# A change to a kernel

A Trainium2 kernel in Tile for eight cores. Each change is traced through the code before it is run; then its result is given, and at the end why.

## The inputs

From the reference program:

~~~python
kernel_name = 'mk_hybrid_d1_jaxref_r8_ab27fc'
~~~

The reference program's inputs, by name, type and shape, before any split over the cores:

~~~text
L0_attn_a_x: bfloat16 [8, 512, 128]
L0_attn_a_W_in: bfloat16 [128, 256]
L0_attn_a_b_in: bfloat16 [256]
L0_attn_a_W_gate: bfloat16 [128, 256]
L0_attn_a_b_gate: bfloat16 [256]
L0_attn_a_conv_w: bfloat16 [256, 1, 4]
L0_attn_a_conv_b: bfloat16 [256]
L0_attn_a_A_log: bfloat16 [256, 16]
L0_attn_a_D_skip: bfloat16 [256]
L0_attn_a_W_delta: bfloat16 [256, 256]
L0_attn_a_b_delta: bfloat16 [256]
L0_attn_a_W_B: bfloat16 [256, 16]
L0_attn_a_W_C: bfloat16 [256, 16]
L0_attn_a_W_out: bfloat16 [256, 128]
L0_attn_a_b_out: bfloat16 [128]
L0_attn_b_w_qkv: bfloat16 [128, 384]
L0_attn_b_b_qkv: bfloat16 [384]
L0_attn_b_w_out: bfloat16 [128, 128]
L0_attn_b_b_out: bfloat16 [128]
L0_ffn_wg: bfloat16 [8, 128]
L0_ffn_bg: bfloat16 [8]
L0_ffn_Wgate: bfloat16 [8, 512, 128]
L0_ffn_Wup: bfloat16 [8, 512, 128]
L0_ffn_Wdown: bfloat16 [8, 128, 512]
~~~

## The kernel

This version passes the check below. Lines that stand in the diff are not repeated here, as marked.

~~~python
from contextlib import ExitStack
import numpy as np
import ml_dtypes
from concourse import mybir
F32, BF, HF = mybir.dt.float32, mybir.dt.bfloat16, mybir.dt.float16
AF = mybir.ActivationFunctionType
OP = mybir.AluOpType
AX = mybir.AxisListType
NEG = -1e30
# ... lines 10 to 16 stand in the diff
    i = np.arange(256)[None, :] - 64
    inside = (np.abs(i - j) <= 64) & (j % 32 != 0)
    win = np.where(inside, 0.0, NEG)
    bd = np.kron(np.eye(8), np.ones((16, 1)))
    sel = np.kron(np.ones((4, 1)), np.kron(np.eye(4), np.ones((8, 1))))
    hsel = np.kron(np.eye(16), np.ones((8, 1)))
    onehot = np.zeros((128, 16, 128))
    onehot[np.arange(16), np.arange(16)] = 1
    sthot = np.zeros((128, 2, 128))
    for t in range(2):
        for hh in range(8):
            sthot[8 * t + hh, t, 16 * hh : 16 * hh + 16] = 1
    full = np.zeros((128, 4, 512))
    for b in range(4):
        qi = np.arange(128)[:, None] + 128 * b
        kj = np.arange(512)[None, :]
        full[:, b] = np.where((kj % 32 == 0) | (np.abs(qi - kj) <= 64), 0.0, NEG)
    near = [eye, bd, sel, hsel, win, np.where(inside, 1.0, 0.0)]
    far = [onehot.reshape(128, 2048), sthot.reshape(128, 256), full.reshape(128, 2048)]
    return [np.concatenate(t, axis=1).astype(ml_dtypes.bfloat16) for t in (near, far)]
def kernel(tc, ins, outs):
    nc = tc.nc
    I = {k[3:]: v for k, v in ins.items()}
    V, S, G, T, SY = nc.vector, nc.scalar, nc.gpsimd, nc.tensor, nc.sync
    near_np, far_np = _consts()
    near_d = nc.inline_tensor(near_np, name="near")
    far_d = nc.inline_tensor(far_np, name="far")
    with (
        tc.sbuf_pool(name="w", bufs=1) as wp,
        tc.sbuf_pool(name="t", bufs=2) as tp,
        tc.psum_pool(name="ps", bufs=2) as pp,
        tc.psum_pool(name="pw", bufs=3) as pq_,
    ):
        mstack = ExitStack()
        mp = mstack.enter_context(tc.sbuf_pool(name="m", bufs=1))
        tm = mstack.enter_context(tc.sbuf_pool(name="tm", bufs=2))
        def ps(shape=(128, 512), dt=F32):
            return pp.tile(list(shape), dt, name="ps", tag="ps")
        def pw(shape=(128, 2, 512), dt=F32):
            return pq_.tile(list(shape), dt, name="pw", tag="pw")
        def col(h):
            return slice(256 * h, 256 * h + 256)
        x0 = wp.tile([128, 4, 128], BF, name="x0")
        SY.dma_start(out=x0[:], in_=I["attn_a_x"][0, :, :].rearrange("(b p) d -> p b d", p=128))
        near = wp.tile([128, near_np.shape[1]], BF, name="near")
        S.dma_start(out=near[:], in_=near_d[:, :])
        cuts = ((0, 128), (128, 136), (136, 140), (140, 156), (156, 412), (412, 668))
        identb, bd, sel, hsel, win, win01 = (near[:, a:b] for a, b in cuts)
        w_in = wp.tile([128, 256], BF, name="w_in")
        SY.dma_start(out=w_in[:], in_=I["attn_a_W_in"][:, :])
        vrow = wp.tile([10, 128], BF, name="vrow")
# ... lines 68 to 74 stand in the diff
        SY.dma_start(out=w_delta[:], in_=I["attn_a_W_delta"][:, :].rearrange("(k p) n -> p k n", p=128))
        w_bc = wp.tile([128, 2, 32], BF, name="w_bc")
        G.dma_start(out=w_bc[:, :, 0:16], in_=I["attn_a_W_B"][:, :].rearrange("(k p) n -> p k n", p=128))
# ... lines 78 to 89 stand in the diff
        SY.dma_start(out=row[:, 384:392], in_=I["ffn_bg"][:].rearrange("(o d) -> o d", o=1))
        vrow2 = wp.tile([10, 128], BF, name="vrow2")
        SY.dma_start(out=vrow2[0:2, :], in_=I["attn_b_b_qkv"][0:256].rearrange("(k p) -> k p", p=128))
        SY.dma_start(out=vrow2[2:10, :], in_=I["ffn_wg"][:, :])
        ba_out, bb_out, bv_row, bg_row, zrow = row[:, 0:128], row[:, 128:256], row[:, 256:384], row[:, 384:392], row[:, 512:1024]
        w_out = wp.tile([128, 2, 128], BF, name="w_out")
        SY.dma_start(out=w_out[:], in_=I["attn_a_W_out"][:, :].rearrange("(k p) n -> p k n", p=128))
        w_qkv = wp.tile([128, 384], BF, name="w_qkv")
        SY.dma_start(out=w_qkv[:], in_=I["attn_b_w_qkv"][:, :])
        w_o = wp.tile([128, 128], BF, name="w_o")
# ... lines 100 to 131 stand in the diff
        sg = mp.tile([128, 2, 512], HF, name="sg")
        delta = mp.tile([128, 2, 512], F32, name="delta")
# ... lines 134 to 149 stand in the diff
        V.tensor_copy(vec[:], p[:])
        b_in, conv_b, b_gate, b_delta, d_skip = (vec[:, 2 * k : 2 * k + 2] for k in range(5))
        for h in range(2):
            transposed(xn0, xT, h)
        for h in range(2):
            c = col(h)
            pz = ps((128, 2, 256))
            for dt in range(2):
                T.matmul(pz[:, dt, :], w_in[:, 128 * dt : 128 * dt + 128], xT[:, c], start=True, stop=True)
# ... lines 159 to 181 stand in the diff
                    for k in range(2):
                        T.matmul(pb[:, b, :], act[:, k, 256 * h + 128 * b : 256 * h + 128 * b + 128], w_bc[:, k, 0:16], start=k == 0, stop=k == 1)
                V.tensor_copy(Btok[:, 2 * h : 2 * h + 2, :], pb[:])
                pu = ps((128, 4, 128), HF)
                for dt in range(2):
# ... lines 187 to 334 stand in the diff
        wgT = wp.tile([128, 8], BF, name="wgT")
# ... lines 336 to 353 stand in the diff
        onehot = far[0:16, 0:2048].rearrange("p (h k) -> p h k", h=16)
        sthot = far[0:16, 2048:2304].rearrange("p (t k) -> p t k", t=2)
        maskfull = far[:, 2304:].rearrange("p (b k) -> p b k", b=4)
        SY.dma_start(out=far[:], in_=far_d[:, :])
        kst = ap.tile([128, 16, 16], HF, name="kst")
        G.memset(kst[:], 0.0)
        vaug = ap.tile([128, 4, 16, 9], BF, name="vaug")
        G.memset(vaug[:, :, :, 8:9], 1.0)
        vst = ap.tile([128, 2, 8, 9], BF, name="vst")
        for t in range(2):
            G.tensor_copy(vst[:, t, :, 8:9], bd.unsqueeze(2))
        bdf = ap.tile([128, 8], F32, name="bdf")
        G.tensor_copy(bdf[:], bd)
        self_ = ap.tile([128, 4], F32, name="self_")
        G.tensor_copy(self_[:], sel)
        onesf16 = ap.tile([16, 1], F32, name="onesf16")
        G.memset(onesf16[:], 1.0)
        xnb = ap.tile([128, 4, 128], HF, name="xnb")
        aT = ap.tile([128, 512], HF, name="aT")
        q = ap.tile([128, 512], HF, name="q")
        kb = ap.tile([128, 512], HF, name="kb")
        kr = ap.tile([128, 4, 512], HF, name="kr")
# ... lines 376 to 414 stand in the diff
                T.matmul(pn[:, m, :], hsel, sq[:, m, :], start=True, stop=True)
            mx2 = ap.tile([16, 2], F32, name="mx2")
            V.reduce_max(mx2[:], pn[:], axis=AX.X)
            big = ap.tile([16, 1], F32, name="big")
            V.tensor_tensor(out=big[:], in0=mx2[:, 0:1], in1=mx2[:, 1:2], op=OP.mult)
            V.tensor_scalar(out=big[:], in0=big[:], scalar1=LIMIT * LIMIT, scalar2=None, op0=OP.is_le)
            pf = ps((1, 1))
            T.matmul(pf[:], big[:], onesf16[:], start=True, stop=True)
            flag = ap.tile([1, 1], mybir.dt.int32, name="flag")
            V.tensor_copy(flag[:], pf[:])
            return flag
        qlo = [max(0, 128 * c - 64) for c in range(4)]
        qhi = [min(512, 128 * c + 192) for c in range(4)]
        on = ap.tile([128, 4, 16, 8], HF, name="on")
        oT = ap.tile([128, 512], HF, name="oT")
        pst = ap.tile([128, 2, 512], BF, name="pst")
        pt_all = ap.tile([128, 4, 16, 256], BF, name="pt_all")
        x3 = wp.tile([128, 4, 128], F32, name="x3")
        xTb2 = wp.tile([128, 512], HF, name="xTb2")
        wr2 = wp.tile([128, 4, 8], HF, name="wr2")
        xn2 = wp.tile([128, 4, 128], HF, name="xn2")
        def strided_scores(shift):
            pss = pw()
            for t in range(2):
                T.matmul(pss[:, t, :], kst[:, 8 * t : 8 * t + 8, :].rearrange("p h k -> p (h k)"), q[:], start=True, stop=shift is None, skip_group_check=True)
                if shift is not None:
                    T.matmul(pss[:, t, :], sthot[:, t, :], shift[:], start=False, stop=True, skip_group_check=True)
            S.activation(pst[:], pss[:], AF.Exp)
        def scores(c, shift):
            n = qhi[c] - qlo[c]
            mo = qlo[c] - (128 * c - 64)
            for g in range(4):
                pe = pw((128, 4, 256))
                if shift is not None:
                    for hf in range(2):
                        T.matmul(
                            pe[:, 2 * hf : 2 * hf + 2, :n], identb, win[:, mo : mo + n].unsqueeze(1).to_broadcast([128, 2, n]),
                            start=True, stop=False, skip_group_check=True,
                        )
                for r in range(4):
                    T.matmul(
                        pe[:, r, :n], kr[32 * g : 32 * g + 32, r, 128 * c : 128 * c + 128], q[32 * g : 32 * g + 32, qlo[c] : qhi[c]],
                        start=shift is None, stop=shift is None, skip_group_check=True,
                    )
# ... lines 459 to 468 stand in the diff
                T.matmul(
                    pO[:, 8 * t : 8 * t + 8, :].rearrange("p h i -> p (h i)"), pst[:, t, 128 * b : 128 * b + 128],
                    vst[:, t, :, :].rearrange("p h i -> p (h i)"), start=t == 0, stop=False, skip_group_check=True,
                )
            for h in range(16):
                o = 128 * b - qlo[b]
                T.matmul(pO[:, h, :], pt_all[:, b, h, o : o + 128], vaug[:, b, h, :], start=False, stop=False, skip_group_check=True)
                if b > 0:
                    o = 128 * b - qlo[b - 1]
                    T.matmul(pO[0:64, h, :], pt_all[:, b - 1, h, o : o + 64], vaug[:, b - 1, h, :], start=False, stop=False, skip_group_check=True)
                if b < 3:
                    T.matmul(pO[64:128, h, :], pt_all[:, b + 1, h, 0:64], vaug[:, b + 1, h, :], start=False, stop=h == 15, skip_group_check=True)
            rc = tp.tile([128, 16, 1], F32, name="rc")
            V.reciprocal(rc[:], pO[:, :, 8:9])
            V.tensor_tensor(out=on[:, b, :, :], in0=pO[:, :, 0:8], in1=rc[:].to_broadcast([128, 16, 8]), op=OP.mult)
        def attn_post(h):
            pt = ps((128, 2, 128), HF)
# ... lines 486 to 508 stand in the diff
                for g in range(4):
                    for r in range(4):
                        pm = ps()
                        T.matmul(pm[:], identb, maskfull[:, b, :], start=True, stop=False, skip_group_check=True)
                        T.matmul(
                            pm[:], q[32 * g : 32 * g + 32, 128 * b : 128 * b + 128], kr[32 * g : 32 * g + 32, r, :],
                            start=False, stop=True, skip_group_check=True,
                        )
                        V.reduce_max(mx[:, b, 4 * g + r : 4 * g + r + 1], pm[:], axis=AX.X)
            nm = ap.tile([128, 4, 16], BF, name="nm")
            V.tensor_scalar(out=nm[:], in0=mx[:], scalar1=-1.0, scalar2=None, op0=OP.mult)
            pt = ps((16, 4, 128), BF)
            for b in range(4):
                T.transpose(pt[:, b, :], nm[:, b, :], identb)
# ... lines 523 to 541 stand in the diff
            for h in range(2):
                cc.wait_inc(cc.sems[h], 16, acquire=[every[:, h, :, :]])
                for r in range(8):
                    (SY if r % 2 else S).dma_start(
# ... lines 546 to 548 stand in the diff
~~~

## The check

Each version is built for the chip and then run in the instruction-level simulator with its race detector on. The run must end, and the outputs must be finite and agree with the reference within bounds. A version can fail by a data race, a semaphore race, a deadlock, NaN or inf, wrong values, a read of memory that it has not written, or a refusal by the build. The simulator fills memory that was never written with NaN and refuses most reads of bytes that still belong to an earlier tile. Tile gives a tile its slot at its first write; tiles of one tag take their slots in the order in which the code first writes them, while other ready work may be reordered; a deadlock over slots is found when the kernel is built. The race detector takes semaphore waits and drains, with what follows from them, as order. Queue order serves between TensorE's matmuls and transposes, except in the row-tile case below; on another engine it does not order a compute instruction's write after an earlier compute instruction's read, whatever the distance. It also counts as data races, when nothing orders them, two engines on one PSUM bank and 32-partition quadrant, reads included; two matmuls from different row tiles of one tiling mode into one bank and quadrant; and two Pool instructions in which different Q7 cores both read or both write the same 16 partitions, the cores being counted from each operand's start partition. A wait on an engine's compute instruction covers its earlier compute instructions. Most reads of SBUF or PSUM bytes last written under another tensor's name are refused, padding included.

## Change 1, to the kernel above

~~~diff
--- before.py
+++ after.py
@@ -10,7 +10,8 @@
 SCALE = 8 ** -0.5
 LIMIT = 60.0
 def input_shard_spec():
-    return {"L0_attn_a_x": (("core_a", "core_b", "hbm"), None, None)}
+    every = (("core_a", "core_b", "hbm"), None, None)
+    return {k: every for k in ("L0_attn_a_x", "L0_ffn_Wgate", "L0_ffn_Wup", "L0_ffn_Wdown")}
 def _consts():
     eye = np.eye(128)
     j = np.arange(128)[:, None]
@@ -68,7 +69,7 @@
         for k, nm in enumerate(("b_in", "conv_b", "b_gate", "b_delta", "D_skip")):
             (SY, S)[k % 2].dma_start(out=vrow[2 * k : 2 * k + 2, :], in_=I["attn_a_" + nm][:].rearrange("(k p) -> k p", p=128))
         convw = wp.tile([128, 2, 4], BF, name="convw")
-        G.dma_start(out=convw[:], in_=I["attn_a_conv_w"][:, :, :].rearrange("(k p) o t -> p k (o t)", p=128))
+        S.dma_start(out=convw[:], in_=I["attn_a_conv_w"][:, :, :].rearrange("(k p) o t -> p k (o t)", p=128))
         w_gate = wp.tile([128, 256], BF, name="w_gate")
         SY.dma_start(out=w_gate[:], in_=I["attn_a_W_gate"][:, :])
         w_delta = wp.tile([128, 2, 256], BF, name="w_delta")
@@ -78,12 +79,12 @@
         alog = wp.tile([128, 2, 16], BF, name="alog")
         G.dma_start(out=alog[:], in_=I["attn_a_A_log"][:, :].rearrange("(k p) n -> p k n", p=128))
         G.dma_start(out=w_bc[:, :, 16:32], in_=I["attn_a_W_C"][:, :].rearrange("(k p) n -> p k n", p=128))
-        raw = mp.tile([128, 3, 8, 4, 128], BF, name="raw")
+        raw = mp.tile([128, 3, 4, 128], BF, name="raw")
         for m, nm in enumerate(("ffn_Wgate", "ffn_Wup")):
-            SY.dma_start(out=raw[:, m, :, :, :], in_=I[nm][:, :, :].rearrange("e (k p) d -> p e k d", p=128))
-        SY.dma_start(out=raw[:, 2, :, :, :].rearrange("p e k h -> p e (k h)"), in_=I["ffn_Wdown"][:, :, :].rearrange("e d h -> d e h"))
+            SY.dma_start(out=raw[:, m, :, :], in_=I[nm][0, :, :].rearrange("(k p) d -> p k d", p=128))
+        SY.dma_start(out=raw[:, 2, :, :].rearrange("p k h -> p (k h)"), in_=I["ffn_Wdown"][0, :, :])
         row = wp.tile([1, 1024], BF, name="row")
-        G.memset(row[:], 0.0)
+        V.memset(row[:], 0.0)
         SY.dma_start(out=row[:, 0:128], in_=I["attn_a_b_out"][:].rearrange("(o d) -> o d", o=1))
         SY.dma_start(out=row[:, 128:256], in_=I["attn_b_b_out"][:].rearrange("(o d) -> o d", o=1))
         SY.dma_start(out=row[:, 256:384], in_=I["attn_b_b_qkv"][256:384].rearrange("(o d) -> o d", o=1))
@@ -100,32 +101,45 @@
         SY.dma_start(out=w_o[:], in_=I["attn_b_w_out"][:, :])
         ones = wp.tile([1, 128], BF, name="ones")
         V.memset(ones[:], 1.0)
-        warm = wp.tile([1, 2], F32, name="warm")
-        V.memset(warm[:], 0.0)
-        S.activation(warm[:, 1:2], warm[:, 0:1], AF.Silu)
         neghalf = wp.tile([128, 4], F32, name="neghalf")
         G.memset(neghalf[:], -0.5)
         xz = mp.tile([128, 2, 516], HF, name="xz")
         G.memset(xz[:, :, 0:4], 0.0)
-        def layernorm(x, xn, h):
+        def ln_steps(x, xn, h):
             st = tp.tile([128, 2, 6], F32, name="st")
             mv = tp.tile([128, 2, 2], F32, name="mv")
             rs = tp.tile([128, 2], F32, name="rs")
             for b in range(2):
                 V.bn_stats(st[:, b, :], x[:, 2 * h + b, :])
+            for b in range(2):
                 V.bn_aggr(mv[:, b, :], st[:, b, :])
             V.tensor_scalar(out=rs[:], in0=mv[:, :, 1], scalar1=1e-5, scalar2=None, op0=OP.add)
             G.tensor_tensor(out=rs[:], in0=rs[:], in1=neghalf[:, 0:2], op=OP.pow)
+            yield
             for b in range(2):
                 V.tensor_scalar(
                     out=xn[:, 2 * h + b, :], in0=x[:, 2 * h + b, :], scalar1=mv[:, b, 0:1], scalar2=rs[:, b : b + 1],
                     op0=OP.subtract, op1=OP.mult,
                 )
-        def transposed(xn, o, h):
+            yield
+        def layernorm(x, xn, h):
+            for _ in ln_steps(x, xn, h):
+                pass
+        def turn_steps(xn, o, h):
             pt = ps((128, 2, 128), HF)
             for b in range(2):
                 T.transpose(pt[:, b, :], xn[:, 2 * h + b, :], identh[:])
             S.copy(o[:, col(h)], pt[:].rearrange("p b t -> p (b t)"))
+            yield
+        def transposed(xn, o, h):
+            for _ in turn_steps(xn, o, h):
+                pass
+        def steps(*gens):
+            for g in gens:
+                yield from g
+        def finish(g):
+            for _ in g:
+                pass
         xn0 = mp.tile([128, 4, 128], HF, name="xn0")
         xT = mp.tile([128, 512], HF, name="xT")
         act = mp.tile([128, 2, 512], HF, name="act")
@@ -134,16 +148,24 @@
         u = mp.tile([128, 2, 512], HF, name="u")
         uT = mp.tile([128, 2, 4, 128], HF, name="uT")
         Btok = mp.tile([128, 4, 16], HF, name="Btok")
+        warm = wp.tile([1, 2], F32, name="warm")
+        V.memset(warm[:], 0.0)
+        S.activation(warm[:, 1:2], warm[:, 0:1], AF.Exp)
+        negA = mp.tile([128, 2, 16], F32, name="negA")
+        load = S.activation(negA[:], alog[:], AF.Exp)
+        with tc.issue_after(load.ins):
+            S.activation(warm[:, 1:2], warm[:, 0:1], AF.Silu)
         identh = wp.tile([128, 128], HF, name="identh")
         V.tensor_copy(identh[:], identb)
         layernorm(x0, xn0, 0)
+        layernorm(x0, xn0, 1)
         convf = mp.tile([128, 2, 4], F32, name="convf")
         V.tensor_copy(convf[:], convw[:])
+        V.tensor_scalar(out=negA[:], in0=negA[:], scalar1=-1.0, scalar2=None, op0=OP.mult)
         dgw = mp.tile([128, 2, 5, 128], BF, name="dgw")
         for dt in range(2):
             for k in range(4):
-                V.tensor_scalar(out=dgw[:, dt, k, :], in0=identb, scalar1=convf[:, dt, k : k + 1], scalar2=None, op0=OP.mult)
-        layernorm(x0, xn0, 1)
+                G.tensor_scalar(out=dgw[:, dt, k, :], in0=identb, scalar1=convf[:, dt, k : k + 1], scalar2=None, op0=OP.mult)
         p = ps((128, 10), BF)
         T.transpose(p[:], vrow[:], identb[:10, :10])
         vec = wp.tile([128, 10], F32, name="vec")
@@ -159,23 +181,19 @@
             xc = slice(4 + 256 * h, 260 + 256 * h)
             V.tensor_scalar(out=xz[:, 0, xc], in0=pz[:, 0, :], scalar1=b_in[:, 0:1], scalar2=None, op0=OP.add)
             S.activation(xz[:, 1, xc], pz[:, 1, :], AF.Identity, bias=b_in[:, 1:2])
-            pg = pw()
-            for dt in range(2):
-                T.matmul(pg[:, dt, 0:256], w_gate[:, 128 * dt : 128 * dt + 128], xT[:, c], start=True, stop=True)
-            pc = pw()
+            pc = [pw((128, 256)), pw((128, 256))]
             for dt in range(2):
                 for k in range(4):
-                    T.matmul(pc[:, dt, 0:256], dgw[:, dt, k, :], xz[:, dt, 1 + k + 256 * h : 257 + k + 256 * h], start=k == 0, stop=k == 3)
-                S.activation(sg[:, dt, c], pg[:, dt, 0:256], AF.Silu, bias=b_gate[:, dt : dt + 1])
-                last_silu = S.activation(act[:, dt, c], pc[:, dt, 0:256], AF.Silu, bias=conv_b[:, dt : dt + 1])
+                    T.matmul(pc[dt][:], dgw[:, dt, k, :], xz[:, dt, 1 + k + 256 * h : 257 + k + 256 * h], start=k == 0, stop=k == 3)
+                last_silu = S.activation(act[:, dt, c], pc[dt][:], AF.Silu, bias=conv_b[:, dt : dt + 1])
         with tc.issue_after(last_silu.ins):
             for h in range(2):
                 c = col(h)
-                pd = pw()
+                pd = [pw((128, 256)), ps((128, 256))]
                 for dt in range(2):
                     for k in range(2):
-                        T.matmul(pd[:, dt, 0:256], w_delta[:, k, 128 * dt : 128 * dt + 128], act[:, k, c], start=k == 0, stop=k == 1)
-                    last_soft = S.activation(delta[:, dt, c], pd[:, dt, 0:256], AF.Softplus, bias=b_delta[:, dt : dt + 1])
+                        T.matmul(pd[dt][:], w_delta[:, k, 128 * dt : 128 * dt + 128], act[:, k, c], start=k == 0, stop=k == 1)
+                    last_soft = S.activation(delta[:, dt, c], pd[dt][:], AF.Softplus, bias=b_delta[:, dt : dt + 1])
                     V.tensor_tensor(out=u[:, dt, c], in0=delta[:, dt, c], in1=act[:, dt, c], op=OP.mult)
                 pb = ps((128, 2, 16))
                 for b in range(2):
@@ -187,148 +205,35 @@
                     for b in range(2):
                         T.transpose(pu[:, 2 * dt + b, :], u[:, dt, 256 * h + 128 * b : 256 * h + 128 * b + 128], identh[:])
                 V.tensor_copy(uT[:, :, 2 * h : 2 * h + 2, :], pu[:].rearrange("p (a b) t -> p a b t", a=2))
-        negA = mp.tile([128, 2, 16], F32, name="negA")
+        xg = mp.tile([128, 2, 512], HF, name="xg")
         with tc.issue_after(last_soft.ins):
-            S.activation(negA[:], alog[:], AF.Exp)
-        V.tensor_scalar(out=negA[:], in0=negA[:], scalar1=-1.0, scalar2=None, op0=OP.mult)
+            for dt in range(2):
+                pg = pw((128, 512))
+                T.matmul(pg[:], w_gate[:, 128 * dt : 128 * dt + 128], xT[:], start=True, stop=True)
+                S.activation(xg[:, dt, :], pg[:], AF.Identity, bias=b_gate[:, dt : dt + 1])
         for dt in range(2):
             V.tensor_scalar(out=dgw[:, dt, 4, :], in0=identb, scalar1=d_skip[:, dt : dt + 1], scalar2=None, op0=OP.mult)
-        wts = wp.tile([128, 3, 8, 4, 128], BF, name="wts")
-        wgt, wut, wdt = (wts[:, m, :, :, :] for m in range(3))
-        def turn_weights(g):
-            m, e = g // 8, g % 8
+        wts = wp.tile([128, 8, 3, 4, 128], BF, name="wts")
+        wgt, wut, wdt = (wts[:, :, m, :, :] for m in range(3))
+        mine = mp.tile([128, 3, 4, 128], BF, name="mine")
+        for m in range(3):
             pt = ps((128, 4, 128), BF)
             for k in range(4):
-                T.transpose(pt[:, k, :], raw[:, m, e, k, :], identb)
-            S.copy(wts[:, m, e, :, :].rearrange("p k d -> p (k d)"), pt[:].rearrange("p k d -> p (k d)"))
-        dAs = [mp.tile([128, 2, 256], F32, name=f"dA{k}") for k in range(4)]
+                T.transpose(pt[:, k, :], raw[:, m, k, :], identb)
+            V.tensor_copy(mine[:, m, :, :], pt[:])
+        with tc.collective(replica_groups=[list(range(8))], shared_outs=[wts[:]], sems=1) as cc:
+            cc.remote_dma_broadcast_einops(
+                wts[:].rearrange("p e m k d -> p e (m k d)"), mine[:].rearrange("p m k d -> p (m k d)"),
+                remote_sem=cc.sems[0], repeat="R p f -> S p R f",
+            )
+            cc.wait_inc(cc.sems[0], 16, acquire=[wts[:]])
+        dAs = [mp.tile([128, 2, 512], F32, name=f"dA{k}") for k in range(4)]
         for d in dAs:
             G.memset(d[:, :, 0:1], 0.0)
-        carry = mp.tile([128, 2, 16], F32, name="carry")
         x1 = wp.tile([128, 4, 128], F32, name="x1")
         def bias_rows(po, brow):
             n = po.shape[1] * po.shape[2]
             T.matmul(po[:].rearrange("p b d -> p (b d)"), ones[:], brow, start=True, stop=False, skip_group_check=True)
-        def scan(hf):
-            c = col(hf)
-            yacc = pw((128, 2, 256))
-            for dt in range(2):
-                T.matmul(yacc[:, dt, :], dgw[:, dt, 4, :], act[:, dt, c], start=dt == 0, stop=False, skip_group_check=True)
-            for n in range(16):
-                dgB = tm.tile([128, 2, 128], HF, name="dgB", bufs=4)
-                G.tensor_tensor(
-                    out=dgB[:],
-                    in0=identb.unsqueeze(1).to_broadcast([128, 2, 128]),
-                    in1=Btok[:, 2 * hf : 2 * hf + 2, n : n + 1].to_broadcast([128, 2, 128]),
-                    op=OP.mult,
-                )
-                if hf == 0:
-                    dA = dAs[n % 4]
-                else:
-                    dA = tm.tile([128, 2, 256], F32, name="dAt", bufs=4)
-                o = 1 - hf
-                for dt in range(2):
-                    last = S.activation(dA[:, dt, o:], delta[:, dt, 256 * hf + o : 256 * hf + 256], AF.Exp, scale=negA[:, dt, n : n + 1])
-                pB = pw((128, 2, 256))
-                for dt in range(2):
-                    for b in range(2):
-                        T.matmul(pB[:, dt, 128 * b : 128 * b + 128], uT[:, dt, 2 * hf + b, :], dgB[:, b, :], start=True, stop=True)
-                h = tm.tile([128, 2, 256], HF, name="h", bufs=4)
-                if hf == 0:
-                    V.tensor_tensor_scan(
-                        h[:].rearrange("p a t -> p (a t)"), dA[:].rearrange("p a t -> p (a t)"), pB[:].rearrange("p a t -> p (a t)"),
-                        0.0, OP.mult, OP.add,
-                    )
-                    V.tensor_copy(carry[:, :, n : n + 1], h[:, :, 255:256])
-                else:
-                    for dt in range(2):
-                        V.tensor_tensor_scan(h[:, dt, :], dA[:, dt, :], pB[:, dt, :], carry[:, dt, n : n + 1], OP.mult, OP.add)
-                pC = ps((128, 256))
-                for k in range(2):
-                    T.matmul(pC[:], w_bc[:, k, 16 + n : 17 + n].to_broadcast([128, 128]), act[:, k, c], start=k == 0, stop=k == 1)
-                cbn = tm.tile([128, 256], HF, name="cbn", bufs=4)
-                S.copy(cbn[:], pC[:])
-                hc = tm.tile([128, 2, 256], HF, name="hc", bufs=4)
-                for dt, eng in ((0, V), (1, G)):
-                    eng.tensor_tensor(out=hc[:, dt, :], in0=h[:, dt, :], in1=cbn[:], op=OP.mult)
-                T.matmul(
-                    yacc[:].rearrange("p a t -> p (a t)"), identh[:], hc[:].rearrange("p a t -> p (a t)"),
-                    start=False, stop=n == 15, skip_group_check=True,
-                )
-                if hf == 0:
-                    turn_weights(n)
-                elif n < 8:
-                    turn_weights(16 + n)
-            return yacc, last
-        def scan_out(hf, yacc):
-            c = col(hf)
-            gated = tm.tile([128, 2, 256], HF, name="gated")
-            V.tensor_tensor(out=gated[:], in0=yacc[:], in1=sg[:, :, c], op=OP.mult)
-            po = ps((128, 2, 128))
-            bias_rows(po, ba_out.unsqueeze(1).to_broadcast([1, 2, 128]))
-            for b in range(2):
-                for k in range(2):
-                    T.matmul(po[:, b, :], gated[:, k, 128 * b : 128 * b + 128], w_out[:, k, :], start=False, stop=k == 1, skip_group_check=True)
-            V.tensor_tensor(out=x1[:, 2 * hf : 2 * hf + 2, :], in0=po[:], in1=x0[:, 2 * hf : 2 * hf + 2, :], op=OP.add)
-        def ffn_pre(x, h, xTb, wr, xn):
-            layernorm(x, xn, h)
-            transposed(xn, xTb, h)
-            pl = ps((128, 2, 8))
-            for b in range(2):
-                T.matmul(pl[:, b, :], xTb[:, 256 * h + 128 * b : 256 * h + 128 * b + 128], wgT[:], start=b == 0, stop=False, skip_group_check=True)
-                T.matmul(pl[:, b, :], ones[:], bg_row, start=False, stop=True, skip_group_check=True)
-            lg = tp.tile([128, 2, 8], F32, name="lg")
-            V.tensor_copy(lg[:], pl[:])
-            m8 = tp.tile([128, 2, 8], F32, name="m8")
-            for b in range(2):
-                V.max(m8[:, b, :], lg[:, b, :])
-            dm = tp.tile([128, 2, 1], F32, name="dm")
-            V.tensor_tensor(out=dm[:], in0=m8[:, :, 0:1], in1=m8[:, :, 1:2], op=OP.subtract)
-            th = tp.tile([128, 2, 1], F32, name="th")
-            S.activation(th[:], dm[:], AF.Tanh, scale=0.5)
-            ga = tp.tile([128, 2, 8], F32, name="ga")
-            gb = tp.tile([128, 2, 8], F32, name="gb")
-            for b in range(2):
-                V.tensor_scalar(out=ga[:, b, :], in0=lg[:, b, :], scalar1=m8[:, b, 1:2], scalar2=0.5, op0=OP.is_ge, op1=OP.mult)
-                V.scalar_tensor_tensor(out=gb[:, b, :], in0=lg[:, b, :], scalar=m8[:, b, 0:1], in1=ga[:, b, :], op0=OP.is_ge, op1=OP.subtract)
-            for b in range(2):
-                V.scalar_tensor_tensor(
-                    out=wr[:, 2 * h + b, :], in0=gb[:, b, :], scalar=th[:, b, :], in1=ga[:, b, :], op0=OP.mult, op1=OP.add
-                )
-        def ffn_body(x, xo, h, xTb, wr):
-            c = col(h)
-            pa = ps((128, 2, 128))
-            bias_rows(pa, zrow[:, 0:256])
-            for e in range(8):
-                pwe = ps((128, 256))
-                for b in range(2):
-                    T.matmul(pwe[:, 128 * b : 128 * b + 128], wr[:, 2 * h + b, e : e + 1].to_broadcast([128, 128]), identh[:], start=True, stop=True)
-                xe = tp.tile([128, 256], HF, name="xe", bufs=4)
-                if e < 2:
-                    V.tensor_tensor(out=xe[:], in0=pwe[:], in1=xTb[:, c], op=OP.mult)
-                else:
-                    wbe = tp.tile([128, 256], HF, name="wbe", bufs=3)
-                    S.copy(wbe[:], pwe[:])
-                    G.tensor_tensor(out=xe[:], in0=wbe[:], in1=xTb[:, c], op=OP.mult)
-                pg = pw((128, 4, 256))
-                for k in range(4):
-                    T.matmul(pg[:, k, :], wgt[:, e, k, :], xTb[:, c], start=True, stop=True)
-                pu = pw((128, 4, 256))
-                for k in range(4):
-                    T.matmul(pu[:, k, :], wut[:, e, k, :], xe[:], start=True, stop=True)
-                sl = tp.tile([128, 4, 256], HF, name="sl", bufs=3)
-                last = S.activation(sl[:], pg[:], AF.Silu)
-                hh = tp.tile([128, 4, 256], HF, name="hh", bufs=3)
-                V.tensor_tensor(out=hh[:], in0=pu[:], in1=sl[:], op=OP.mult)
-                for k in range(4):
-                    for b in range(2):
-                        T.matmul(
-                            pa[:, b, :], hh[:, k, 128 * b : 128 * b + 128], wdt[:, e, k, :],
-                            start=False, stop=(e == 7 and k == 3), skip_group_check=True,
-                        )
-            V.tensor_tensor(out=xo, in0=pa[:], in1=x[:, 2 * h : 2 * h + 2, :], op=OP.add)
-            return last
-        yacc, _ = scan(0)
         p = ps((128, 10), BF)
         T.transpose(p[:], vrow2[:], identb[:10, :10])
         vec2 = wp.tile([128, 2], F32, name="vec2")
@@ -336,18 +241,163 @@
         V.tensor_copy(vec2[:], p[:, 0:2])
         V.tensor_copy(wgT[:], p[:, 2:10])
         bq, bk = vec2[:, 0:1], vec2[:, 1:2]
+        manual = ExitStack()
+        EN = mybir.EngineType
+        manual.enter_context(tc.manual_schedule(engines={EN.PE, EN.Activation, EN.DVE, EN.Pool}))
+        yacc = pw()
+        for dt in range(2):
+            T.matmul(yacc[:, dt, :], dgw[:, dt, 4, :], act[:, dt, :], start=True, stop=False)
+        dgBs, pBs, hcs = {}, {}, {}
+        def prep(n):
+            dgBs[n] = tm.tile([128, 4, 128], HF, name="dgB", bufs=3)
+            G.tensor_tensor(
+                out=dgBs[n][:], in0=identb.unsqueeze(1).to_broadcast([128, 4, 128]),
+                in1=Btok[:, :, n : n + 1].to_broadcast([128, 4, 128]), op=OP.mult,
+            )
+        def inputs(n):
+            for dt in range(2):
+                S.activation(dAs[n % 4][:, dt, 1:512], delta[:, dt, 1:512], AF.Exp, scale=negA[:, dt, n : n + 1])
+            pBs[n] = pw()
+            for dt in range(2):
+                for b in range(4):
+                    T.matmul(pBs[n][:, dt, 128 * b : 128 * b + 128], uT[:, dt, b, :], dgBs[n][:, b, :], start=True, stop=True)
+        def gather(n):
+            for dt in range(2):
+                T.matmul(yacc[:, dt, :], identh[:], hcs[n][:, dt, :], start=False, stop=n == 15)
+        prep(0)
+        prep(1)
+        inputs(0)
+        for n in range(16):
+            if n + 2 < 16:
+                prep(n + 2)
+            if n + 1 < 16:
+                inputs(n + 1)
+            pC = ps()
+            for k in range(2):
+                T.matmul(pC[:], w_bc[:, k, 16 + n : 17 + n].to_broadcast([128, 128]), act[:, k, :], start=k == 0, stop=k == 1)
+            cbn = tm.tile([128, 512], HF, name="cbn", bufs=3)
+            S.copy(cbn[:], pC[:])
+            h = tm.tile([128, 2, 512], HF, name="h", bufs=3)
+            V.tensor_tensor_scan(
+                h[:].rearrange("p a t -> p (a t)"), dAs[n % 4][:].rearrange("p a t -> p (a t)"), pBs[n][:].rearrange("p a t -> p (a t)"),
+                0.0, OP.mult, OP.add,
+            )
+            hcs[n] = tm.tile([128, 2, 512], HF, name="hc", bufs=3)
+            for dt, eng in ((0, V), (1, G if n < 15 else V)):
+                eng.tensor_tensor(out=hcs[n][:, dt, :], in0=h[:, dt, :], in1=cbn[:], op=OP.mult)
+            if n > 0:
+                gather(n - 1)
+        for dt in range(2):
+            S.activation(sg[:, dt, :], xg[:, dt, :], AF.Silu)
+        gather(15)
+        def scan_out(h):
+            c = col(h)
+            gated = tm.tile([128, 2, 256], HF, name="gated")
+            V.tensor_tensor(out=gated[:], in0=yacc[:, :, c], in1=sg[:, :, c], op=OP.mult)
+            yield
+            po = ps((128, 2, 128))
+            bias_rows(po, ba_out.unsqueeze(1).to_broadcast([1, 2, 128]))
+            for b in range(2):
+                for k in range(2):
+                    T.matmul(po[:, b, :], gated[:, k, 128 * b : 128 * b + 128], w_out[:, k, :], start=False, stop=k == 1, skip_group_check=True)
+            V.tensor_tensor(out=x1[:, 2 * h : 2 * h + 2, :], in0=po[:], in1=x0[:, 2 * h : 2 * h + 2, :], op=OP.add)
+        def ffn_pre(x, h, xTb, wr, xn):
+            yield from ln_steps(x, xn, h)
+            yield from turn_steps(xn, xTb, h)
+            pl = ps((128, 2, 8))
+            for b in range(2):
+                T.matmul(pl[:, b, :], xTb[:, 256 * h + 128 * b : 256 * h + 128 * b + 128], wgT[:], start=b == 0, stop=False, skip_group_check=True)
+                T.matmul(pl[:, b, :], ones[:], bg_row, start=False, stop=True, skip_group_check=True)
+            lg = tp.tile([128, 2, 8], F32, name="lg")
+            V.tensor_copy(lg[:], pl[:])
+            m8 = tp.tile([128, 2, 8], F32, name="m8")
+            for b in range(2):
+                V.max(m8[:, b, :], lg[:, b, :])
+            dm = tp.tile([128, 2, 1], F32, name="dm")
+            V.tensor_tensor(out=dm[:], in0=m8[:, :, 0:1], in1=m8[:, :, 1:2], op=OP.subtract)
+            th = tp.tile([128, 2, 1], F32, name="th")
+            ga = tp.tile([128, 2, 8], F32, name="ga")
+            gb = tp.tile([128, 2, 8], F32, name="gb")
+            for b in range(2):
+                V.tensor_scalar(out=ga[:, b, :], in0=lg[:, b, :], scalar1=m8[:, b, 1:2], scalar2=0.5, op0=OP.is_ge, op1=OP.mult)
+                if b == 0:
+                    S.activation(th[:], dm[:], AF.Tanh, scale=0.5)
+                V.scalar_tensor_tensor(out=gb[:, b, :], in0=lg[:, b, :], scalar=m8[:, b, 0:1], in1=ga[:, b, :], op0=OP.is_ge, op1=OP.subtract)
+            yield
+            for b in range(2):
+                V.scalar_tensor_tensor(
+                    out=wr[:, 2 * h + b, :], in0=gb[:, b, :], scalar=th[:, b, :], in1=ga[:, b, :], op0=OP.mult, op1=OP.add
+                )
+            yield
+        def ffn_body(x, xo, h, xTb, wr, first=(), side=()):
+            c = col(h)
+            first, side = iter(first), iter(side)
+            pa = None
+            xes, pgs, sls, hhs = {}, {}, {}, {}
+            def weigh(e):
+                pwe = ps((128, 256))
+                for b in range(2):
+                    T.matmul(pwe[:, 128 * b : 128 * b + 128], wr[:, 2 * h + b, e : e + 1].to_broadcast([128, 128]), identh[:], start=True, stop=True)
+                xes[e] = tp.tile([128, 256], HF, name="xe", bufs=4)
+                if e < 2:
+                    V.tensor_tensor(out=xes[e][:], in0=pwe[:], in1=xTb[:, c], op=OP.mult)
+                else:
+                    wbe = tp.tile([128, 256], HF, name="wbe", bufs=3)
+                    S.copy(wbe[:], pwe[:])
+                    G.tensor_tensor(out=xes[e][:], in0=wbe[:], in1=xTb[:, c], op=OP.mult)
+            def gate(e):
+                pg = pw((128, 4, 256))
+                for k in range(4):
+                    T.matmul(pg[:, k, :], wgt[:, e, k, :], xTb[:, c], start=True, stop=True)
+                sls[e] = tp.tile([128, 4, 256], HF, name="sl", bufs=3)
+                S.activation(sls[e][:], pg[:], AF.Silu)
+            def up(e):
+                pu = pw((128, 4, 256))
+                for k in range(4):
+                    T.matmul(pu[:, k, :], wut[:, e, k, :], xes[e][:], start=True, stop=True)
+                hhs[e] = tp.tile([128, 4, 256], HF, name="hh", bufs=3)
+                V.tensor_tensor(out=hhs[e][:], in0=pu[:], in1=sls[e][:], op=OP.mult)
+            def down(e):
+                for k in range(4):
+                    for b in range(2):
+                        T.matmul(
+                            pa[:, b, :], hhs[e][:, k, 128 * b : 128 * b + 128], wdt[:, e, k, :],
+                            start=False, stop=(e == 7 and k == 3), skip_group_check=True,
+                        )
+            gate(0)
+            next(first, None)
+            gate(1)
+            finish(first)
+            weigh(0)
+            weigh(1)
+            for e in range(8):
+                if 0 < e < 7:
+                    gate(e + 1)
+                up(e)
+                if e == 0:
+                    pa = ps((128, 2, 128))
+                    bias_rows(pa, zrow[:, 0:256])
+                if e + 2 < 8:
+                    weigh(e + 2)
+                next(side, None)
+                if e > 0:
+                    down(e - 1)
+                next(side, None)
+            down(7)
+            finish(side)
+            V.tensor_tensor(out=xo, in0=pa[:], in1=x[:, 2 * h : 2 * h + 2, :], op=OP.add)
         xTb1 = wp.tile([128, 512], HF, name="xTb1")
         wr1 = wp.tile([128, 4, 8], HF, name="wr1")
         xn1 = wp.tile([128, 4, 128], HF, name="xn1")
         x2 = wp.tile([128, 4, 128], F32, name="x2")
-        scan_out(0, yacc)
-        ffn_pre(x1, 0, xTb1, wr1, xn1)
-        yacc, last_exp = scan(1)
-        scan_out(1, yacc)
-        ffn_pre(x1, 1, xTb1, wr1, xn1)
-        with tc.issue_after(last_exp.ins):
-            ffn_body(x1, x2[:, 0:2, :], 0, xTb1, wr1)
-        mstack.close()
+        c0, c1 = (steps(scan_out(h), ffn_pre(x1, h, xTb1, wr1, xn1)) for h in range(2))
+        next(c0)
+        next(c1)
+        next(c0)
+        next(c0)
+        next(c1)
+        next(c0)
+        ffn_body(x1, x2[:, 0:2, :], 0, xTb1, wr1, first=c0, side=c1)
         astack = ExitStack()
         ap = astack.enter_context(tc.sbuf_pool(name="a", bufs=1))
         far = ap.tile([128, far_np.shape[1]], BF, name="far")
@@ -376,39 +426,39 @@
         sq = ap.tile([128, 2, 512], BF, name="sq")
         def attn_pre(h):
             c = col(h)
-            layernorm(x2, xnb, h)
-            transposed(xnb, aT, h)
+            yield from ln_steps(x2, xnb, h)
+            yield from turn_steps(xnb, aT, h)
             pqk = ps((128, 2, 256))
-            for m in range(2):
+            for m in (1, 0):
                 T.matmul(pqk[:, m, :], w_qkv[:, 128 * m : 128 * m + 128], aT[:, c], start=True, stop=True)
             S.activation(kb[:, c], pqk[:, 1, :], AF.Identity, bias=bk)
             V.tensor_scalar(out=q[:, c], in0=pqk[:, 0, :], scalar1=bq, scalar2=SCALE, op0=OP.add, op1=OP.mult)
+            pv = ps((128, 2, 128))
+            bias_rows(pv, bv_row.unsqueeze(1).to_broadcast([1, 2, 128]))
+            for b in range(2):
+                T.matmul(pv[:, b, :], aT[:, 256 * h + 128 * b : 256 * h + 128 * b + 128], w_qkv[:, 256:384], start=False, stop=True, skip_group_check=True)
             for r in range(4):
                 (G if h == 0 else V).tensor_scalar(out=kr[:, r, c], in0=kb[:, c], scalar1=self_[:, r : r + 1], scalar2=None, op0=OP.mult)
+            V.tensor_copy(vaug[:, 2 * h : 2 * h + 2, :, 0:8], pv[:].rearrange("p c (h i) -> p c h i", i=8))
+            yield
             for g in range(4):
                 G.tensor_copy(kst[32 * g : 32 * g + 32, 4 * g : 4 * g + 4, 8 * h : 8 * h + 8], kr[32 * g : 32 * g + 32, :, 256 * h : 256 * h + 256 : 32])
-            pv = ps((128, 2, 128))
-            bias_rows(pv, bv_row.unsqueeze(1).to_broadcast([1, 2, 128]))
-            for b in range(2):
-                T.matmul(pv[:, b, :], aT[:, 256 * h + 128 * b : 256 * h + 128 * b + 128], w_qkv[:, 256:384], start=False, stop=True, skip_group_check=True)
-            V.tensor_copy(vaug[:, 2 * h : 2 * h + 2, :, 0:8], pv[:].rearrange("p c (h i) -> p c h i", i=8))
             G.tensor_tensor(out=sq[:, 0, c], in0=q[:, c], in1=q[:, c], op=OP.mult)
             G.tensor_tensor(out=sq[:, 1, c], in0=kb[:, c], in1=kb[:, c], op=OP.mult)
-        attn_pre(0)
-        last_silu = ffn_body(x1, x2[:, 2:4, :], 1, xTb1, wr1)
-        attn_pre(1)
-        pvs = ps((128, 128))
-        T.matmul(pvs[:], ones[:], bv_row, start=True, stop=False)
-        aTst = ap.tile([128, 8, 16], HF, name="aTst")
-        V.tensor_copy(aTst[:], aT[:, 0:512:32].unsqueeze(1).to_broadcast([128, 8, 16]))
-        T.matmul(pvs[:], aTst[:].rearrange("p a b -> p (a b)"), w_qkv[:, 256:384], start=False, stop=True)
-        for t in range(2):
-            V.tensor_tensor(
-                out=vst[:, t, :, 0:8],
-                in0=pvs[:, 64 * t : 64 * t + 64].rearrange("p (h i) -> p h i", i=8),
-                in1=bdf[:].unsqueeze(2).to_broadcast([128, 8, 8]),
-                op=OP.mult,
-            )
+            yield
+        def strided_values():
+            pvs = ps((128, 128))
+            T.matmul(pvs[:], ones[:], bv_row, start=True, stop=False)
+            aTst = ap.tile([128, 8, 16], HF, name="aTst")
+            V.tensor_copy(aTst[:], aT[:, 0:512:32].unsqueeze(1).to_broadcast([128, 8, 16]))
+            T.matmul(pvs[:], aTst[:].rearrange("p a b -> p (a b)"), w_qkv[:, 256:384], start=False, stop=True)
+            for t in range(2):
+                V.tensor_tensor(
+                    out=vst[:, t, :, 0:8],
+                    in0=pvs[:, 64 * t : 64 * t + 64].rearrange("p (h i) -> p h i", i=8),
+                    in1=bdf[:].unsqueeze(2).to_broadcast([128, 8, 8]),
+                    op=OP.mult,
+                )
         def largest():
             pn = pw((16, 2, 512))
             for m in range(2):
@@ -459,10 +509,10 @@
                     if shift is not None:
                         T.matmul(pe[:, r, :n], onehot[:, 4 * g + r, :], shift[:, qlo[c] : qhi[c]], start=False, stop=True, skip_group_check=True)
                 pt = pt_all[:, c, 4 * g : 4 * g + 4, :n]
-                last = S.activation(pt, pe[:, :, :n], AF.Exp)
+                S.activation(pt, pe[:, :, :n], AF.Exp)
                 if shift is None:
                     V.tensor_tensor(out=pt, in0=pt, in1=win01[:, mo : mo + n].unsqueeze(1).to_broadcast([128, 4, n]), op=OP.mult)
-            return last
+                yield
         def values(b):
             pO = ps((128, 16, 9))
             for t in range(2):
@@ -486,23 +536,35 @@
             for b in range(2):
                 T.transpose(pt[:, b, :], on[:, 2 * h + b, :, :].rearrange("p h i -> p (h i)"), identh[:])
             V.tensor_copy(oT[:, col(h)], pt[:].rearrange("p b t -> p (b t)"))
+            yield
             po = ps((128, 2, 128))
             bias_rows(po, bb_out.unsqueeze(1).to_broadcast([1, 2, 128]))
             for b in range(2):
                 T.matmul(po[:, b, :], oT[:, 256 * h + 128 * b : 256 * h + 128 * b + 128], w_o[:], start=False, stop=True, skip_group_check=True)
             V.tensor_tensor(out=x3[:, 2 * h : 2 * h + 2, :], in0=po[:], in1=x2[:, 2 * h : 2 * h + 2, :], op=OP.add)
-            ffn_pre(x3, h, xTb2, wr2, xn2)
-        def attend(shift):
-            scores(0, shift)
+            yield from ffn_pre(x3, h, xTb2, wr2, xn2)
+        def attend(shift, before=()):
+            before = iter(before)
+            for _ in scores(0, shift):
+                next(before, None)
+                next(before, None)
+            finish(before)
+            if shift is None:
+                strided_values()
             strided_scores(shift)
-            scores(1, shift)
+            finish(scores(1, shift))
             values(0)
-            scores(2, shift)
+            finish(scores(2, shift))
             values(1)
-            attn_post(0)
-            scores(3, shift)
+            post = attn_post(0)
+            for _ in scores(3, shift):
+                next(post, None)
+                next(post, None)
             values(2)
+            next(post, None)
+            next(post, None)
             values(3)
+            finish(post)
         def true_max():
             mx = ap.tile([128, 4, 16], F32, name="mx")
             for b in range(4):
@@ -523,19 +585,18 @@
             shift = ap.tile([16, 512], BF, name="shift")
             V.tensor_copy(shift[:], pt[:].rearrange("p b t -> p (b t)"))
             return shift
-        with tc.issue_after(last_silu.ins):
-            attend(None)
-            flag = largest()
+        ffn_body(x1, x2[:, 2:4, :], 1, xTb1, wr1, side=attn_pre(0))
+        attend(None, before=attn_pre(1))
+        flag = largest()
         safe_heads = nc.values_load(flag[0:1, 0:1], min_val=0, max_val=16)
         with tc.If(safe_heads < 16):
             attend(true_max())
-        attn_post(1)
-        astack.close()
+        post = attn_post(1)
         every = wp.tile([128, 2, 8, 256], BF, name="every")
         x4 = wp.tile([128, 4, 128], BF, name="x4")
         with tc.collective(replica_groups=[list(range(8))], shared_outs=[every[:]], sems=2) as cc:
             for h in range(2):
-                ffn_body(x3, x4[:, 2 * h : 2 * h + 2, :], h, xTb2, wr2)
+                ffn_body(x3, x4[:, 2 * h : 2 * h + 2, :], h, xTb2, wr2, side=post if h == 0 else ())
                 cc.remote_dma_broadcast_einops(
                     every[:, h, :, :], x4[:, 2 * h : 2 * h + 2, :].rearrange("p b d -> p (b d)"), remote_sem=cc.sems[h], repeat="R p f -> S p R f"
                 )
@@ -546,3 +607,6 @@
                         out=outs[0][r, 256 * h : 256 * h + 256, :].rearrange("(b p) d -> p b d", p=128),
                         in_=every[:, h, r, :].rearrange("p (b d) -> p b d", b=2),
                     )
+        manual.close()
+        astack.close()
+        mstack.close()
~~~

### Trace

1. Hunks in order.
- `input_shard_spec` also shards the three expert weights on axis 0.
- `convw` loads on the S queue.
- `raw` shrinks to [128,3,4,128]; loads take index 0. The `row` memset goes to V.
- `ln_steps`/`turn_steps` become generators.
- `warm` and `negA` move up; four `dgw` products go to G.
- `pc` and `pd` become lists of one-bank tiles; `xg` is new.
- `wts` becomes [128,8,3,4,128], filled by a first collective with one semaphore from `mine`.
- The scan runs over 512 columns in one pass, without `carry`, under `tc.manual_schedule` for PE, ACT, DVE, Pool.
- Scan output, router, experts and attention interleave by generators.
- `mstack` and `astack` stay open to the end.

2. Shards. Does index 0 give the wanted expert? `I["ffn_Wdown"][0, :, :]` is one [128,512] matrix, and `raw[:, 2, :, :]` holds 4·128 columns. Core r holds expert r by the same mesh tuple that places `attn_a_x`, and the final gather stores rank r to `outs[0][r]`. So slot R of `wts` is expert R. Within it the order is (m k d) on both sides: `mine` is "p (m k d)", 1536 elements; `wts` is "p e (m k d)", 8×1536. `wgt` is then [128,8,4,128], indexed `wgt[:, e, k, :]`: consistent.

3. The weight transpose. `raw[:, m, k, :]` is [128,128] BF; four go to one BF tile of 1024 bytes, unit stride and even length, so elements land at their addresses. V copies from PSUM, legal. `mine` is fully written for m=0..2 before the broadcast.

4. Collective order. Who writes `wts` before PE reads it? `cc.wait_inc(cc.sems[0], 16, acquire=[wts[:]])` precedes every read in code, and `gate` reads the acquired tile. The target 16 with eight senders is the form of the later gather; how the library splits the increments is not printed. Each collective asks for its own semaphores. No crossbar transposes run beside the remote writes, so the hang that the Trainium skill's page "Debugging Trainium Hangs" describes does not arise.

5. `convw` on S. HWDGE cannot cast, per the DMA page. Could conv_w be float32? Some printed loads of other inputs into BF tiles go through SY and S already (`w_in`, the `vrow` biases). Nothing printed gives conv_w another dtype; a small doubt stays.

6. The pre-manual part. `negA`: Exp writes, V multiplies by -1 in place, and the scan's `scale=negA` reads later. `issue_after(load.ins)` forces only the Silu warm-up after the Exp, an edge pointing forward. `xg` is written after `last_soft`; the PE matmuls get no edge. `ps` order in the h loop: `pd[1]`, `pb`, `pu`. With two slots `pu` takes that of `pd[1]`, released by Softplus, which `u` needs anyway, or that of `pb`, released by V's copy into `Btok`. No cycle. `xz` columns 1..3 come from the memset of 0:4; h=1 reads 257.., written by h=0 and h=1.

7. Scan slots, `pw` bufs=3, two banks each; `ps` two of one bank: 8 banks. `yacc` holds one. `inputs(0)`: pB0. n=0: `inputs(1)`: pB1, three held; then scan 0 frees pB0. n=1: `inputs(2)` takes pB0's slot. n=14: pB15 with pB14 held. n=15: none new. Never four.
`dgB` bufs=3: preps 0, 1, 2, then prep(3) at n=1 waits for inputs(0), earlier on PE. `hc` bufs=3: at n=3 hc3 takes hc0's slot, read by gather(0) at n=1. `h` and `cbn` likewise. `dAs`: inputs(4) at n=3 overwrites dA0 after scan 0 at n=0.

8. Scan values. Columns 0 of both halves are memset to 0, and `dAs[n % 4][:, dt, 1:512]` never overwrites them. In the flat 1024 run, zero decay at 0 and 512 restarts the state per half. The carry between token halves is now implicit, since one row covers 512 tokens. pB spans two adjacent banks in one tile and each matmul stays in 512 bytes of one.

9. `yacc` flags. Each dt is 512 fp32, exactly one bank; the `start=True` for dt=1 does not clear dt=0's bits. gather(n) has start=False, and stop falls at 15. `gather(15)` follows the V multiplies for both halves at n=15. `xg` through Silu gives `sg` before the `gated` reads.

10. Generator counts. c0 yields: gated; ln; ln; turn; router; wr. Plain `next(c0)` runs four times, ending after the turn, so `xTb1` half 0 exists for `gate(0)`. c1 is advanced twice: gated, then po/x1 and statistics. `next(first)` does the router, `finish(first)` writes `wr1` before `weigh(0)`. c1 ends as side: e=0 normalise and turn, e=1 router and weights. Half 1 of `wr1` is ready before the second body.

11. `ps` under the fixed order: does `pa` plus one free slot deadlock? `pa` is first written at e=0 after `up(0)`. Then weigh(2): pwe, read by S at once. Side: pt, copied before its yield; pl, copied to `lg` before its yield. `attn_pre` writes pqk, reads it by S and V, then opens pv and copies it before the yield. No side tile is held over a yield, so one slot suffices; e=7 adds none. `pw`: pg0, pg1, pu0, pg2 as pg0 is freed by its Silu. `sl`: gate(3) reuses sl0, read in up(0). `xe` bufs=4 and `wbe` bufs=3 are consumed in order.

12. Pool tags across generators: `st`, `mv`, `rs` bufs=2. c0's set, then c1's; c0's normalise precedes c1's statistics. The attention ones come one at a time.

13. Attention. `ffn_body(..., side=attn_pre(0))` reads x2 half 0, done. scores(0) at g=0 reads kr columns 0..127 and q 0..191, all half 0. `before` finishes before `strided_values`, which reads `aT` in both halves, and before `strided_scores`, which reads all of kst. scores(1) needs q to 320: half 1 done. values(1) uses pt_all 0..2, after scores(2). In scores(3), post's first step reads `on` 0 and 1. The leftover `attn_post(1)` starts inside the last h=0 body, after `values(3)`, and ends there before h=1 reads `xTb2`, `wr2`.

14. Conflicts. pqk is one bank read by S and V: Tile's same-bank tracking orders them. kst copies on Pool start at partitions 32g and read `kr`, written at start 0 on Pool for h=0: a true dependency on the same tile, so Tile gives a wait. With `shift` None, the row-tile matmuls of each g have their own `pe`, with an ACT read between slot uses.

15. Space, now that both stacks are live. wp about 53 KiB (`wts` 24, `every` 8); mp about 44 (`dAs` 16, `delta` 4, `raw` and `mine` 3 each); tm 20; tp about 17; ap about 58 (`pt_all` 32, `far` 8.5). About 192 KiB against about 208 usable: more than 5 KiB clear.

16. Closing order. `manual.close()` comes before `astack.close()` although `astack` was entered later; they are independent ExitStacks, and the pools still close innermost first. How the builder treats `tc.If` and the collective inside the manual block is not shown.

17. Weighing. No printed line closes a slot cycle, reads unwritten bytes or loses a sum. The riskiest new access is PE's read of `wts` filled by remote cores, closed by `cc.wait_inc(..., acquire=[wts[:]])`. Next is the fixed order with `pa` held, closed by reading each side tile before its yield. What remains is unseen builder behaviour. The forecast is a pass.

Verdict before the run: it passes the check (chance of passing: 77 in 100).

### Result

The version passed the check.

## Why change 1 passed

A near version deadlocked:

~~~text
concourse.bass_interp.DeadlockException: Deadlock detected!
Tile ps_2629 (needed by I-2630, InstMatmult from kernel.py::343) is waiting for a slot of tag 'ps' (without tag= or offset=, a tile's tag is its name) of pool 'ps' (bufs=2); all of that tag's slots are held by ps_2525, ps_2612.
If the tiles on a line above must be live at the same time, raise bufs= for their tag or give some of them another tag.
Core 0, ins I-2631, InstMatmult from kernel.py::343 deadlocked waiting for instruction I-2630, InstMatmult from kernel.py::343 to start in instruction I-2631
[cut]
~~~

From that version to this one (the hunks that bear on the fault; 5 others are left out):

~~~diff
--- before.py
+++ after.py
@@ -130,5 +130,4 @@
             for b in range(2):
                 T.transpose(pt[:, b, :], xn[:, 2 * h + b, :], identh[:])
-            yield
             S.copy(o[:, col(h)], pt[:].rearrange("p b t -> p (b t)"))
             yield
@@ -539,5 +536,4 @@
             for b in range(2):
                 T.transpose(pt[:, b, :], on[:, 2 * h + b, :, :].rearrange("p h i -> p (h i)"), identh[:])
-            yield
             V.tensor_copy(oT[:, col(h)], pt[:].rearrange("p b t -> p (b t)"))
             yield
@@ -546,5 +542,4 @@
             for b in range(2):
                 T.matmul(po[:, b, :], oT[:, 256 * h + 128 * b : 256 * h + 128 * b + 128], w_o[:], start=False, stop=True, skip_group_check=True)
-            yield
             V.tensor_tensor(out=x3[:, 2 * h : 2 * h + 2, :], in0=po[:], in1=x2[:, 2 * h : 2 * h + 2, :], op=OP.add)
             yield from ffn_pre(x3, h, xTb2, wr2, xn2)
~~~

The easiest place to break is tag `ps`: two slots, and `pa` keeps one through nearly the whole of `ffn_body`. Under `tc.manual_schedule` the engines follow the written order. From the first write of `pa` on, every `weigh` (2 to 7) and every side tile must therefore share the other slot.

In `turn_steps`, the transposes into `pt` are followed at once by `S.copy(o[:, col(h)], ...)`, before the `yield`. The slot's release is thus queued on S ahead of the next `S.copy(wbe[:], pwe[:])`.

The near version yielded between the transposes and that copy, and twice more in `attn_post`. Counting yields for `side=post` in the last h=0 body puts that stop at the second `next(side)` of e=2. Then `weigh(5)` at e=3 needs a slot while `pa` and `pt` hold both. The copy that frees `pt` stands on S behind the `wbe` copy, which waits for `pwe`: a cycle.

The message names tags, not variables. Counting one id per tile and instruction from `ps_2525` as `pa` gives `pt` 2612, `pwe` 2629 and its first matmul 2630, so this pair is likely. I-2631 would be the second `pwe` matmul.

The slot rule comes from the message. The order on S comes from the code, fixed by `tc.manual_schedule`.

On a chip. No chip run of this version is shown, and a pass in the simulator leaves that open.

The trace in hindsight. The forecast was right. Step 11 decided it: with `pa` held, "one slot suffices" because "No side tile is held over a yield". That is the property the near version lacks. The trace did not separate the engines, and the S queue is what turns a held tile into a cycle.

Step 1 is false in two details that decide nothing: eight `dgw` products go to G, four for each `dt`, not four; and `warm` moves down, to just after `Btok`, while only `negA` moves up. 

Step 4 left open how the count of 16 splits. It is settled: each of eight senders adds 2, and later uses of `wts` wait through `acquire`. The pass settles, for the check, the doubts left in step 5 on the dtype of `conv_w` and in step 16 on `tc.If` and the collective inside the manual block. The one in step 16 rested on unprinted facts.

To carry over. When generators interleave work under a fixed schedule, count the yields to find which PSUM tiles are held at each new allocation of their tag. Then check that the read which frees one is not queued, on its own engine, behind an instruction that waits for the new tile.
